# A change to a kernel

A Trainium2 kernel in raw Bass. Each change is traced through the code before it is run; then its result is given, and at the end why.

## The inputs

From the reference program:

~~~python
kernel_name = 'mk_gps_d1_gnn_r8_59c911'
~~~

The reference program's inputs, by name, type and shape:

~~~text
x: float32 [1250, 768]
src: int32 [21250]
dst: int32 [21250]
L0_gnn_norm_g: float32 [768]
L0_gnn_norm_b: float32 [768]
L0_gnn_W1: float32 [768, 768]
L0_gnn_a_src1: float32 [4, 192]
L0_gnn_a_dst1: float32 [4, 192]
L0_gnn_b1: float32 [768]
L0_gnn_W2: float32 [768, 192]
L0_gnn_a_src2: float32 [2, 96]
L0_gnn_a_dst2: float32 [2, 96]
L0_gnn_b2: float32 [192]
L0_gnn_Wu: float32 [960, 768]
L0_gnn_bu: float32 [768]
L0_mix_kqv_w: float32 [2304, 768]
L0_mix_kqv_b: float32 [2304]
L0_mix_proj_w: float32 [768, 768]
L0_mix_proj_b: float32 [768]
L0_mix_w: float32 [12, 32, 64]
L0_ffn_router_w: float32 [8, 768]
L0_ffn_w1: float32 [8, 256, 768]
L0_ffn_w2: float32 [8, 768, 256]
~~~

## The kernel

This version passes the check below. Parts that the changes do not touch are left out, as marked.

~~~python
import math
from contextlib import ExitStack
import concourse.bass as bass
from concourse import mybir
P = 128
def gps_layer(nc, x, src, dst, norm_g, norm_b, W1, a_src1, a_dst1, b1, W2, a_src2, a_dst2, b2, Wu, bu,
              kqvT, kq_b, v_b, projT, proj_b, mix_w, routerT, w1T, w2T, out):
    F32, F32R, BF16 = mybir.dt.float32, mybir.dt.float32r, mybir.dt.bfloat16
    I32, U32, U16, U8 = mybir.dt.int32, mybir.dt.uint32, mybir.dt.uint16, mybir.dt.uint8
    ALU, ACT, AX = mybir.AluOpType, mybir.ActivationFunctionType, mybir.AxisListType
    N, D = x.shape
    NT = -(-N // P)
    T = NT * P
    LAST = N - (NT - 1) * P
    KD = D // P
    HALF = D // 2
# ... lines 17 to 19 left out
    E, _, FI = w1T.shape
# ... lines 21 to 41 left out
    with ctx:
# ... lines 43 to 46 left out
        before = sb("before", [P, BW])
# ... lines 48 to 54 left out
        accb = sb("accb", [P, D])
        row_t = sb("row_t", [P, D])
        row_b = sb("row_b", [P, D])
# ... lines 58 to 63 left out
        KD_ = sb("KD", [P, 3, P])
# ... lines 65 to 82 left out
        def at(name, off, shape, dt=F32):
            return nc.alloc_sbuf_tensor_at(name, shape, dt, offset=BASE + off)
# ... lines 85 to 98 left out
        xrow = at("xrow", 61440, [P, NT, D])
# ... lines 100 to 105 left out
        M_hi, M_lo = at("M_hi", 73728, [P, 3, D], F32R), at("M_lo", 82944, [P, 3, D], F32R)
# ... lines 107 to 114 left out
        whole = [at(f"whole{i}", SL[i], [P, KD, D]) for i in range(3)]
# ... lines 116 to 140 left out
        DE = D + EM
# ... lines 142 to 152 left out
        x1 = at("x1", 61440, [P, NT, D])
        o2T = [[at(f"o2T{i}{j}", 7680 + 1024 * (2 * i + j), [C2, 2, P], F32R) for j in range(2)] for i in range(2)]
        junk_y = at("junk_y", 105472, [P, D], BF16)
        yrow = [at(f"yrow{i}", 108544 + 3072 * i, [P, D]) for i in range(4)]
        f1_all, f2_all = at("f1_all", 132512, [P, E, KD, FI]), at("f2_all", 12288, [P, E, 2, D])
        NP_ = (2 * N + E * (P - 1)) // P
# ... lines 159 to 166 left out
        mark_a, mark_m = at("mark_a", 0, [P, NM, NP_], BF16), at("mark_m", 1536, [P, NM, 2, NP_], BF16)
        mark_g = at("mark_g", 4608, [P, 2 * NT, 3, NP_], BF16)
# ... lines 169 to 181 left out
        beyond, list_f, gates, owner_f = (small(n, [P, NP_]) for n in ("beyond", "list_f", "gates", "owner_f"))
        fetch, send = small("fetch", [P, NP_], U32), at("send", 97280, [P, 2, NP_], U32)
        owner = small("owner", [P, NP_], I32)
        dm, dv, du = (small(n, [P, E]) for n in ("dm", "dv", "du"))
# ... lines 186 to 195 stand in the diff
        table = [dram(f"table{i}", (TAB + UNUSED, 1), U16) for i in range(2)]
        table_rows = [t[0:TAB, :].rearrange("(s d) o -> s (d o)", d=T) for t in table]
        key_d = dram("key_d", (GR, P))
        acc_d = dram("acc_d", (T, D))
        s_d, m_d = dram("s_d", (2 * H1 * NT, P)), dram("m_d", (H1 * 2 * NT, P))
        v_d, b1w2_d = dram("v_d", (D, D)), dram("b1w2_d", (1, WX))
        y_d = dram("y_d", (T, D))
        def row_of(d, k):
            return d.rearrange("(k t) p -> k (t p)", t=NT)[k:k + 1, :].broadcast_to([P, T])
        def sem(name):
            return ctx.enter_context(nc.semaphore(name))
# ... lines 207 to 213 left out
        hi_done = sem("hi_done")
        blank_done, consts_done, bias_done = sem("blank_done"), sem("consts_done"), sem("bias_done")
        dve_step, act_step = sem("dve_step"), sem("act_step")
# ... lines 217 to 224 stand in the diff
        xn_done, rs2_done = sem("xn_done"), sem("rs2_done")
        accb_done, q_part = sem("accb_done"), sem("q_part")
        kv_blank = sem("kv_blank")
        qn_ready, qn_hi_done, qn_done, m_hi_done = (sem(n) for n in ("qn_ready", "qn_hi_done", "qn_done", "m_hi_done"))
        wa_hi_done, wa_done, wag_done = (sem(n) for n in ("wa_hi_done", "wa_done", "wag_done"))
# ... lines 230 to 237 stand in the diff
        a_in = [sem(f"a_in{i}") for i in range(H1)]
        cnt_in = [sem(f"cnt_in{i}") for i in range(NT)]
        cnt_done, max_done = sem("cnt_done"), sem("max_done")
# ... lines 241 to 246 left out
        y_done, tables_done = sem("y_done"), sem("tables_done")
        y_out = [sem(f"y_out{i}") for i in range(4)]
        f_in = sem("f_in")
# ... lines 250 to 259 stand in the diff
        groups, order = {}, []
        def reserve(*name):
            groups[name] = (len(order) % 8, len(order) // 8)
            order.append(name)
# ... lines 264 to 290 left out
        def after_q(j):
# ... lines 292 to 295 left out
            if j in (10, 14):
                return [("D", g, (j - 10) // 4) for g in range(3)]
# ... lines 298 to 307 left out
        for hf in range(2):
            for t in range(NT):
                reserve("u", hf, t)
                if (hf, t) == (0, 1):
                    for g in range(3):
                        reserve("D", g, 2)
# ... lines 314 to 363 left out
        reserve("yT", 0, 0), reserve("yT", 0, 1)
        for a in range(NP_ + 1):
            if a < NP_:
                reserve("F", a)
            if a + 1 < NP_:
                reserve("yT", a + 1, 0), reserve("yT", a + 1, 1)
# ... lines 370 to 375 left out
            if a < NP_:
# ... lines 377 to 387 left out
        def finished(eng, *name):
            b, used = groups[name]
            eng.wait_ge(bank_full[b], used + 1)
            return bank[b]
# ... lines 392 to 403 left out
        def free(*name):
            return bank_free[groups[name][0]]
# ... lines 406 to 409 left out
        kT, qT, vT = (kqvT[:, i * D:(i + 1) * D] for i in range(3))
        LOADS = [(2, kT, 0, None), (1, kT, 1, None), (0, W1, None, None), (2, vT, None, ("b1w2",)),
                 (0, projT, None, ("wT", KD - 1, 1)), (1, qT, 0, ("k", 1, 2, KD - 1)), (2, qT, 1, ("kvt",)),
                 (0, Wu[0:D, :], 0, ("M", 2, 1)), (1, Wu[0:D, :], 1, ("q", 2, KD - 1)),
# ... lines 414 to 423 left out
        def _(sp):
# ... lines 425 to 467 left out
            sp.dma_start(row_b[:, :], v_b.broadcast_to([P, D])).then_inc(rows_in, 16)
            sp.dma_start(rw_raw[:, :, 0:E], routerT.rearrange("(k p) e -> p k e", p=P)).then_inc(router_in, 16)
            for c in range(5, NCH):
# ... lines 471 to 484 left out
                if c == 21:
# ... lines 486 to 490 left out
                    sp.dma_start(accb[:, :], bu.broadcast_to([P, D])).then_inc(rows_in, 16)
                    sp.dma_start(row_t[:, :], proj_b.broadcast_to([P, D])).then_inc(rows_in, 16)
# ... lines 493 to 520 left out
            sp.dma_start(wuo_raw[:, :, 0:D], Wu[D:, :].rearrange("(k p) n -> p k n", p=C2)).then_inc(g_in, 16)
# ... lines 522 to 527 left out
            def load_expert(w_all, w, e):
                sp.dma_start(w_all[:, e, :, :], w[e].rearrange("(k p) n -> p k n", p=P)).then_inc(f_in, 16)
# ... lines 530 to 536 left out
            for t in range(NT):
                evacuated(sp, "fin", t, 0), evacuated(sp, "fin", t, 1)
                sp.dma_start(out[t * P:t * P + rows(t), :], x1[0:rows(t), t, :]).then_inc(out_sent, 16)
            sp.wait_ge(out_sent, 16 * NT)
            for i in range(2):
                sp.wait_ge(added_out[i], 16 * NP_)
        @block.gpsimd
        def _(pool):
            nc.gpsimd.memset(zero[:, :], 0).then_inc(zero_done, 1)
            nc.gpsimd.memset(first[:, :], OFFSET).then_inc(zero_done, 1)
# ... lines 547 to 568 left out
            pool.wait_ge(zero_done, 2)
# ... lines 570 to 621 left out
            nc.gpsimd.tensor_tensor(wuo_lo[:, :, :], wuo_raw[:, :, :], wuo_hi[:, :, :].bitcast(F32), ALU.subtract).then_inc(g_split, 1)
# ... lines 623 to 634 left out
            for t in range(NT):
                pool.wait_ge(rs3_done, 1 if t in ROOTS[0] else 2)
                if t >= 4:
                    pool.wait_ge(y_out[t % 4], 16 * (t // 4))
# ... lines 639 to 641 left out
            for i in range(4):
                pool.wait_ge(y_out[i], 16 * len(range(i, NT, 4)))
# ... lines 644 to 649 left out
            def send_rows(a, hf):
                if a == 0:
                    pool.wait_ge(send_done, 1)
                    pool.wait_ge(out_sent, 16 * NT)
# ... lines 654 to 672 left out
        def split_half_hi(act, i):
            loaded(act, i)
            k = SLOT[i]
            nc.scalar.activation(w_hi[k][:, :, :], w_raw[k][:, :, :], ACT.Copy).then_inc(w_hi_done, 1)
        def split_half_lo(dve, i):
            k = SLOT[i]
            dve.wait_ge(w_hi_done, SPLITS.index(i) + 1)
            nc.vector.tensor_tensor(w_lo[k][:, :, :], w_raw[k][:, :, :], w_hi[k][:, :, :].bitcast(F32),
                                    ALU.subtract).then_inc(w_split, 1)
# ... lines 682 to 696 left out
        def transposed(b, hf):
            return b[:, 0:3 * P].rearrange("p (k t) -> p k t", k=3)
        @block.scalar
        def _(act):
# ... lines 701 to 705 left out
            def hi_part(dst_hi, src_ap, *name):
                finished(act, *name)
                nc.scalar.activation(dst_hi, src_ap, ACT.Copy).then_inc(hi_done, 1)
# ... lines 709 to 732 left out
            def w1_turned(k):
                for q in range(2):
                    b = finished(act, "wT", k, q)
                    nc.scalar.activation(w1_t[k % 2][:, 3 * q:3 * q + 3, :], transposed(b, q), ACT.Copy).then_inc(free("wT", k, q), 1)
            def v_rows(k):
# ... lines 738 to 741 left out
                for hf in range(2):
                    pair = finished(act, "V", k, hf)[:, 0:2 * WX].rearrange("p (h n) -> p h n", h=2)
                    cols = wa[:, k, :].rearrange("p (j h) -> p h j", h=H1)[:, 2 * hf:2 * hf + 2, :]
                    nc.scalar.activation(cols, pair[:, :, C1:WX], ACT.Copy).then_inc(wa_full, 1)
# ... lines 746 to 750 left out
            for j, (hf, c, m) in enumerate(K_MAIN):
# ... lines 752 to 754 left out
                if j == 2:
                    root(3, slice(8, NT))
# ... lines 757 to 768 left out
            step(nc.scalar.activation(b1w2[0:1, :], finished(act, "b1w2")[0:1, 0:WX], ACT.Copy))
# ... lines 770 to 773 left out
            for m in range(KD):
                nc.scalar.activation(G[:, m, :], finished(act, "G", m)[:, 0:MH * M], ACT.Copy).then_inc(free("G", m), 1)
            nc.scalar.activation(ks_row[:, :], finished(act, "ks")[:, 0:MH * M], ACT.Copy).then_inc(free("ks"), 1)
            step(nc.scalar.activation(KVbd[:, :, :], ones[:, :].unsqueeze(1).broadcast_to([P, KD, P]), ACT.Copy, scale=0.0))
            def mixing_blocks():
                b = finished(act, "kvt")
                pairs = b[:, 0:MH * M].rearrange("p (k f) -> p k f", k=KD)
                for q in range(2):
                    for a in range(2):
                        r, f = slice(HD * a, HD * (a + 1)), M * a
                        ins = nc.scalar.activation(KVbd[r, q:KD:2, 64 * q + f:64 * q + f + M], pairs[r, q:KD:2, f:f + M], ACT.Copy)
# ... lines 785 to 788 left out
                for a in range(4):
                    r = slice(M * a, M * (a + 1))
                    ins = nc.scalar.activation(KD_[r, :, r], sums[r, :, r], ACT.Copy)
# ... lines 792 to 796 left out
            def d_out(g, c):
                s, w = CHUNKS[c]
                i = 3 * c + g
                b = finished(act, "D", g, c)
# ... lines 801 to 804 left out
                nc.scalar.activation(Dp[i % 2][:, 0:w], b[:, 0:w], ACT.Identity, bias=eps_c[:, 0:1]).then_inc(free("D", g, c), 1)
            def qn_high(g, c):
                s, w = CHUNKS[c]
                act.wait_ge(qn_ready, 3 * c + g + 1)
                nc.scalar.activation(qn_hi[g][:, s:s + w], qpT[:, g, s:s + w], ACT.Copy).then_inc(qn_hi_done, 1)
            for j, (c, m) in enumerate(Q_MAIN):
# ... lines 811 to 819 left out
                if j == 3:
                    split_half_hi(act, Q0 + 1)
                    for g in range(3):
                        for hf in range(2):
# ... lines 824 to 826 left out
                            nc.scalar.activation(M_hi[:, g, hf * HALF:(hf + 1) * HALF], b[:, 0:HALF],
                                                 ACT.Copy).then_inc(m_hi_done, 1)
# ... lines 829 to 841 left out
            def weight_rows(hf):
                s = slice(hf * HALF, (hf + 1) * HALF)
                b = finished(act, "wb", hf)
                act.wait_ge(accb_done, 1)
                nc.scalar.activation(row_t[:, s], b[:, 0:HALF], ACT.Copy).then_inc(free("wb", hf), 1)
            def h1_out(hf, t):
                b = finished(act, "h1", hf, t)
                heads = h1[:, t, 2 * hf:2 * hf + 2, 0:SO].rearrange("p h (e c) -> p h e c", e=H2)
                nc.scalar.activation(heads[:, :, :, 0:C2], b[:, 0:HALF].rearrange("p (h e c) -> p h e c", h=2, e=H2),
                                     ACT.Copy, scale=rs2[:, t:t + 1]).then_inc(free("h1", hf, t), 1)
# ... lines 852 to 856 left out
            nc.scalar.activation(wag_hi[:, :, :], wag[:, :, :], ACT.Copy).then_inc(wa_hi_done, 1)
            split_gain_hi(act, A0)
            weight_rows(0)
            for c, (s, w) in enumerate(CHUNKS):
# ... lines 861 to 864 left out
                nc.scalar.activation(sc_row[c][:, 0:w], b[0:NS, 0:w], ACT.Copy).then_inc(free("sc", c), 1)
# ... lines 866 to 882 left out
            def rows_out(stage, k, h, row):
                for c, (s, w) in enumerate(CHUNKS):
                    b = finished(act, stage, *k, h, c)
                    nc.scalar.activation(row[:, s:s + w], b[:, 0:w], ACT.Copy).then_inc(free(stage, *k, h, c), 1)
# ... lines 887 to 908 left out
            for k in range(2):
                for m in range(2):
                    b = finished(act, "wuT", k, m)
                    nc.scalar.activation(wuoT[:, k, 3 * m:3 * m + 3, :], b[:, 0:3 * C2].rearrange("p (m c) -> p m c", m=3),
                                         ACT.Copy).then_inc(free("wuT", k, m), 1)
            nc.scalar.activation(lr[:, NT, :], finished(act, "rsum")[:, 0:EM], ACT.Copy).then_inc(free("rsum"), 1)
# ... lines 915 to 917 left out
            step(nc.scalar.activation(wuo_raw[:, :, D:DE], b[0:C2, 0:2 * EM].rearrange("p (k e) -> p k e", k=2), ACT.Copy))
            nc.scalar.sem_inc(free("wuR"), 1)
            nc.scalar.activation(wuo_hi[:, :, :], wuo_raw[:, :, :], ACT.Copy).then_inc(g_hi_done, 1)
            for t in range(NT + 1):
                if t < NT:
                    for h in range(2):
# ... lines 924 to 926 left out
                        nc.scalar.activation(x1T[i % 3][:, :, :], transposed(finished(act, "rT", t, h), h),
                                             ACT.Copy).then_inc(free("rT", t, h), 1)
                if t:
                    nc.scalar.activation(lrow[:, (t - 1) * P:t * P], finished(act, "lrT", t - 1)[0:EM, 0:P],
                                         ACT.Copy).then_inc(free("lrT", t - 1), 1)
# ... lines 932 to 934 left out
            nc.scalar.activation(lr[:, 0:NT, :], finished(act, "lr")[:, 0:NT * EM].rearrange("p (t e) -> p t e", t=NT),
                                 ACT.Copy).then_inc(free("lr"), 1)
# ... lines 937 to 947 left out
            def rows_away(t):
                act.wait_ge(y_done, t + 1)
                nc.scalar.dma_start(y_d[t * P:(t + 1) * P, :], yrow[t % 4][:, :]).then_inc(y_out[t % 4], 16)
            for t in range(NT + 1):
# ... lines 952 to 957 left out
                if t == NT - 1:
                    root(5, slice(0, 6))
            squares(NT - 1)
            root(6, slice(6, NT))
# ... lines 962 to 968 left out
                rows_away(t)
            def turned_rows(a):
                if a >= 2:
# ... lines 972 to 988 stand in the diff
            def step(ins):
                steps[0] += 1
                ins.then_inc(dve_step, 1)
                dve.wait_ge(dve_step, steps[0])
            def lo_part(dst_lo, src_ap, dst_hi, *name):
                dve.wait_ge(hi_done, hi_count[name])
                nc.vector.tensor_tensor(dst_lo, src_ap, dst_hi.bitcast(F32), ALU.subtract).then_inc(free(*name), 1)
            roots = [0]
            def inv_std_begin(mvt, tiles=slice(0, NT)):
                roots[0] += 1
                nc.vector.tensor_scalar(nt1[:, tiles], mvt[:, tiles, 1], EPS, None, ALU.add).then_inc(var_done, 1)
            def inv_std_end(rs, tiles=slice(0, NT)):
# ... lines 1001 to 1006 left out
            def inv_std(mvt, rs, tiles=slice(0, NT)):
# ... lines 1008 to 1011 left out
            def tile_stats(rows_t, t, mvt):
                nc.vector.bn_stats(stats[:, t, 0, :], rows_t[:, t, 0:HALF]).then_inc(dve_step, 1)
                nc.vector.bn_stats(stats[:, t, 1, :], rows_t[:, t, HALF:D]).then_inc(dve_step, 1)
# ... lines 1015 to 1022 left out
            nc.vector.memset(rw_raw[:, :, E:E + 1], -1.0 / D).then_inc(mean_done, 1)
# ... lines 1024 to 1033 left out
            step(nc.vector.tensor_tensor(key_off[:, :].rearrange("p (c k) -> p c k", k=KW),
                                         key[:, :].rearrange("p (c k) -> p c k", k=KW),
                                         trash_c[:, :].unsqueeze(1).broadcast_to([P, GR // KW, KW]), ALU.subtract))
            step(nc.vector.tensor_copy(iota8[:, :], iota8i[:, :]))
            def x_lo(tiles):
                for t in tiles:
                    for h in range(2):
                        s = (slice(None), slice(3 * h, 3 * h + 3), slice(t * P, (t + 1) * P))
                        lo_part(xnT[1][s], transposed(psum("xT", t, h), h), xnT[0][s], "xT", t, h)
            for tiles in SPANS:
# ... lines 1044 to 1046 left out
                inv_std(mv, rs1, slice(tiles[0], tiles[-1] + 1))
                for t in tiles:
                    nc.vector.tensor_scalar(xrow[:, t, :], xrow[:, t, :], mv[:, t, 0:1], rs1[:, t:t + 1],
                                            ALU.subtract, ALU.mult).then_inc(xn_done, 1)
# ... lines 1051 to 1053 left out
            def compare_chunk(c):
# ... lines 1055 to 1064 left out
                s = slice(c * KC, (c + 1) * KC)
# ... lines 1066 to 1104 left out
            for g in range(3):
                for hf in range(2):
                    i, s = 2 * g + hf, slice(hf * HALF, (hf + 1) * HALF)
                    dve.wait_ge(m_hi_done, i + 1)
                    nc.vector.tensor_tensor(M_lo[:, g, s], finished(dve, "M", g, hf)[:, 0:HALF], M_hi[:, g, s].bitcast(F32),
                                            ALU.subtract).then_inc(free("M", g, hf), 1)
            split_half_lo(dve, U0)
            for c, (s, w) in enumerate(CHUNKS):
                for g in range(3):
                    evacuated(dve, "D", g, c)
# ... lines 1115 to 1117 left out
                for g in range(3):
                    dve.wait_ge(qn_hi_done, 3 * c + g + 1)
                    nc.vector.tensor_tensor(qn_lo[:, g, s:s + w], qpT[:, g, s:s + w], qn_hi[g][:, s:s + w].bitcast(F32),
                                            ALU.subtract).then_inc(qn_done, 1)
# ... lines 1122 to 1142 left out
            for hf in range(2):
                for t in range(NT):
# ... lines 1145 to 1147 left out
                    if (hf, t) == (0, 2):
                        dve.wait_ge(wa_hi_done, 1)
                        nc.vector.tensor_tensor(wag_lo[:, :, :], wag[:, :, :], wag_hi[:, :, :].bitcast(F32),
                                                ALU.subtract).then_inc(wag_done, 1)
# ... lines 1152 to 1158 left out
            nc.vector.tensor_copy(ident_b[:, :], ident[:, :]).then_inc(ident_done, 1)
# ... lines 1160 to 1163 left out
            for i in range(NT):
                r = slice(i * P, (i + 1) * P)
                dve.wait_ge(cnt_in[i], 32)
                nc.vector.tensor_tensor(cnt[i][:, r], cnt[i][:, r], ident[:, :], ALU.add).then_inc(cnt_diag, 1)
            maxima = [0]
            def masked_max(pen_t, rows_a, hs, dt):
# ... lines 1170 to 1172 left out
                for h in hs:
                    if rows_a is a_row and dt == 0:
                        dve.wait_ge(a_in[h], 16)
                    ins = nc.vector.tensor_tensor_reduce(
                        out=junk_m[:, :], in0=rows_a[h][:, :], in1=pen_t[:, :], scale=1.0, scalar=-3e38,
                        op0=ALU.subtract, op1=ALU.max, accum_out=mxc[:, h, dt:dt + 1])
                    step(ins) if h != hs[-1] else ins.then_inc(max_done, 1)
            def leaky_max(heads, h, n):
# ... lines 1181 to 1184 left out
                step(nc.vector.tensor_tensor(ucol[:, h:h + n, 0, :], sc, mc, ALU.subtract))
                nc.vector.scalar_tensor_tensor(out=ucol[:, h:h + n, 1, :], in0=sc, scalar=SLOPE, in1=mc, op0=ALU.mult,
                                               op1=ALU.subtract).then_inc(m_done, 1)
# ... lines 1188 to 1265 left out
            def bias_of_layer():
                dve.wait_ge(rows_in, 112)
                step(nc.vector.tensor_tensor(row_t[:, 0:HALF], row_t[:, 0:HALF], row_t[:, HALF:D], ALU.add))
# ... lines 1269 to 1298 left out
            def root_begin(tiles):
                dve.wait_ge(sq_done, tiles[-1] + 1)
                roots[0] += 1
                s = slice(tiles[0], tiles[-1] + 1)
                nc.vector.tensor_scalar(nt1[:, s], mv3[:, s, 1], 1.0 / D, EPS, ALU.mult, ALU.add).then_inc(var_done, 1)
            def root_end(tiles):
                inv_std_end(rs2, slice(tiles[0], tiles[-1] + 1))
# ... lines 1306 to 1323 left out
            nc.vector.tensor_tensor(prob[:, :, :], prob[:, :, :], over_e(r10[:, :]), ALU.subtract).then_inc(logits_done, 1)
# ... lines 1325 to 1328 left out
            tok, iota_t, of_tile = cst[:, 138:139], cst[:, 0:NP_], cst[:, 139:LT0]
# ... lines 1330 to 1358 left out
            chosen_at = slice(0, 2 * NT)
            step(nc.vector.tensor_reduce(out=spot[:, chosen_at], in_=pick[:, :, :, :], op=ALU.add, axis=AX.X))
            def marks(s, n):
                step(nc.vector.tensor_copy(spot_i[:, s], spot[:, s]))
                step(nc.vector.tensor_scalar(spot_b[:, s], spot_i[:, s], P - 1, None, ALU.bitwise_and))
                step(nc.vector.tensor_scalar(spot_a[:, s], spot_i[:, s], 7, None, ALU.logical_shift_right))
                step(nc.vector.tensor_tensor(mark_b[:, s, :], cst_i[:, 0:P].unsqueeze(1).broadcast_to([P, n, P]),
                                             spot_b[:, s].unsqueeze(2).broadcast_to([P, n, P]), ALU.is_equal))
                step(nc.vector.tensor_tensor(mark_a[:, s, :], cst_i[:, 0:NP_].unsqueeze(1).broadcast_to([P, n, NP_]),
# ... lines 1368 to 1373 stand in the diff
            lb = finished(dve, "list")
            step(nc.vector.scalar_tensor_tensor(out=list_f[:, :], in0=lb[:, 0:NP_], scalar=float(P), in1=beyond[:, :], op0=ALU.mult, op1=ALU.add))
            step(nc.vector.tensor_tensor(list_f[:, :], list_f[:, :], lb[:, NP_:2 * NP_], ALU.add))
            nc.vector.tensor_copy(fetch[:, :], list_f[:, :]).then_inc(fetch_done, 1)
            nc.vector.sem_inc(free("list"), 1)
            step(nc.vector.tensor_tensor(ends_at[:, :, :], iota_t.unsqueeze(2).broadcast_to([P, NP_, E]),
# ... lines 1380 to 1385 stand in the diff
            step(nc.vector.tensor_tensor(dv[:, :], diagonal(place), dm[:, :], ALU.is_ge))
            step(nc.vector.tensor_tensor(dv[:, :], dv[:, :], diagonal(chosen), ALU.mult))
            step(nc.vector.tensor_scalar(dv[:, :], dv[:, :], -1.0, 1.0, ALU.mult, ALU.add))
            nc.vector.tensor_copy(outside[:, :], dv[:, :]).then_inc(outside_done, 1)
# ... lines 1390 to 1392 left out
            nc.vector.tensor_scalar(bal[:, :], b[:, 0:E], 1.0, 1.0 - 0.9, ALU.subtract, ALU.mult).then_inc(free("imp"), 1)
# ... lines 1394 to 1404 left out
            for i in range(3):
                step(nc.vector.tensor_copy(g_part[i][:, :], g2[:, :]))
                if i < 2:
                    step(nc.vector.tensor_tensor(g2[:, :], g2[:, :], g_part[i][:, :], ALU.subtract))
# ... lines 1409 to 1414 stand in the diff
            nc.vector.sem_inc(free("rank"), 1)
            step(nc.vector.tensor_scalar(du[:, :], end_of[:, :], float(P), None, ALU.mult))
            step(nc.vector.tensor_tensor(du[:, :], spot[:, dummies], du[:, :], ALU.is_lt))
            step(nc.vector.tensor_tensor(du[:, :], du[:, :], dv[:, :], ALU.mult))
# ... lines 1419 to 1426 left out
            def expert_rows(a):
                if a == 0:
                    db = finished(dve, "dlist")
                    step(nc.vector.scalar_tensor_tensor(out=list_f[:, :], in0=db[:, 0:NP_], scalar=float(P), in1=list_f[:, :],
                                                        op0=ALU.mult, op1=ALU.add))
                    step(nc.vector.tensor_tensor(list_f[:, :], list_f[:, :], db[:, NP_:2 * NP_], ALU.add))
                    step(nc.vector.tensor_scalar(send[:, 0, :], list_f[:, :], 2.0, None, ALU.mult))
                    nc.vector.tensor_scalar(send[:, 1, :], list_f[:, :], 2.0, 1.0, ALU.mult, ALU.add).then_inc(send_done, 1)
                    nc.vector.sem_inc(free("dlist"), 1)
                    gb = finished(dve, "glist")
                    step(nc.vector.tensor_reduce(out=gates[:, :], op=ALU.add, axis=AX.X,
                                                 in_=gb[:, 0:3 * NP_].rearrange("p (i a) -> p a i", i=3)))
                    nc.vector.sem_inc(free("glist"), 1)
                    dve.wait_ge(out_sent, 16 * NT)
                for hf in range(2):
                    if a >= 3:
                        dve.wait_ge(added_out[hf], 16 * (a - 2))
                    b = finished(dve, "S", a, hf)
                    ins = nc.vector.tensor_scalar(orow[a % 3][:, hf * HALF:(hf + 1) * HALF], b[:, 0:HALF], gates[:, a:a + 1], None, ALU.mult)
                    ins.then_inc(orow_done, 1)
                dve.wait_ge(orow_done, 2 * (a + 1))
# ... lines 1448 to 1457 stand in the diff
                return nc.tensor.matmul(o, l, r, start=first, stop=last)
            def mm3(o, lhs, rhs, first, last):
                mm(o, lhs[0], rhs[0], first, False)
                mm(o, lhs[0], rhs[1], False, False)
                return mm(o, lhs[1], rhs[0], False, last)
# ... lines 1463 to 1482 left out
            def k_features(j):
# ... lines 1484 to 1486 left out
                for i in range(CHUNKS[c][1] // P):
                    o = b[:, 64 * i:64 * (i + 1)]
                    mm(o, kq[j % 2][0][:, i * P:(i + 1) * P], wk[:, m, :], True, False)
                    ins = mm(o, kq[j % 2][1][:, i * P:(i + 1) * P], negk[:, :], False, True)
# ... lines 1491 to 1494 left out
            def fold_weights(k):
                evacuated(pe, "wT", k, 0), evacuated(pe, "wT", k, 1)
                for hf in range(2):
                    b = take(pe, "V", k, hf)
                    mm(b[:, 0:2 * WX], w1_t[k % 2][:, 3 * hf + 1, :], w2x[:, hf, 1:3, :].rearrange("p s n -> p (s n)"), True, False)
                    mm(b[:, 0:WX], w1_t[k % 2][:, 3 * hf, :], w2x[:, hf, 0, :], False, False)
                    mm(b[:, WX:2 * WX], w1_t[k % 2][:, 3 * hf + 2, :], w2x[:, hf, 3, :], False, True).then_inc(full("V", k, hf), 1)
            for j, (hf, c, m) in enumerate(K_MAIN):
# ... lines 1503 to 1508 left out
                for k in range(KD):
                    ins = mm3(b[:, 0:w], wt(K0 + hf, k, (m % 3) * P, P), xn(k, s, w), k == 0, k == KD - 1)
# ... lines 1511 to 1529 left out
            for f in range(2):
                for s, (k, r0, r1) in enumerate(SLOT_ROWS):
                    k = 3 * f + k
                    ins = mm(b[:, 0:WX], gb_c[:, 2, k:k + 1].broadcast_to([P, P]), w2x[:, f, s, :], f == 0 and s == 0, f == 1 and s == 3)
            ins.then_inc(full("b1w2"), 1)
            for m in range(KD):
                b = take(pe, "G", m)
                for t in range(NT):
# ... lines 1538 to 1541 left out
                    ins = mm(b[:, 0:MH * M], xrow[0:rows(t), t, m * P:(m + 1) * P], kp[0:rows(t), t, :], t == 0, t == NT - 1)
                ins.then_inc(full("G", m), 1)
            b = take(pe, "ks")
            for t in range(NT):
                ins = mm(b[:, 0:MH * M], ones[0:rows(t), :], kp[0:rows(t), t, :], t == 0, t == NT - 1)
            ins.then_inc(full("ks"), 1)
            def keys_by_values():
# ... lines 1549 to 1552 left out
                for p in range(KD):
                    o = b[:, 2 * M * p:2 * M * (p + 1)]
                    for k in range(KD):
                        mm(o, whole[SLOT[WV]][:, k, p * P:(p + 1) * P], G[:, k, 2 * M * p:2 * M * (p + 1)], k == 0, False)
                    ins = mm(o, row_b[0:1, p * P:(p + 1) * P], ks_row[0:1, 2 * M * p:2 * M * (p + 1)], False, True)
# ... lines 1558 to 1562 left out
            def mix_weights():
                evacuated(pe, "kvt")
                loaded(pe, PR)
                for g in range(3):
                    for hf in range(2):
                        b = take(pe, "M", g, hf)
                        for q in range(2):
                            ins = mm(b[:, 0:HALF], KVbd[:, 2 * g + q, :],
                                     whole[SLOT[PR]][:, 2 * g + q, hf * HALF:(hf + 1) * HALF], q == 0, q == 1)
                        ins.then_inc(full("M", g, hf), 1)
            def norms(c):
                s, w = CHUNKS[c]
                evacuated(pe, "ksT")
                for g in range(3):
                    evacuated(pe, "qf", c, g)
                    b = take(pe, "D", g, c)
                    mm(b[:, 0:w], KD_[:, g, :], qpT[:, g, s:s + w], True, True).then_inc(full("D", g, c), 1)
            def q_features(j):
# ... lines 1581 to 1584 left out
                mm(b[:, 0:w], wq[:, m, :], kq[j % 2][0][:, 0:w], m % 2 == 0, False)
                ins = mm(b[:, 0:w], negq[:, m % 2, :], kq[j % 2][1][:, 0:w], False, m % 2 == 1)
                ins.then_inc(full("qf", c, m // 2) if m % 2 else q_part, 1)
            pe.wait_ge(consts_in, 16 * N_CONST)
            for j, (c, m) in enumerate(Q_MAIN):
# ... lines 1590 to 1592 left out
                for k in range(KD):
                    ins = mm3(b[:, 0:w], wt(Q0 + m // 3, k, (m % 3) * P, P), xn(k, s, w), k == 0, k == KD - 1)
# ... lines 1595 to 1604 left out
            def bias_rows(hf):
                loaded(pe, A0 + hf)
                b = take(pe, "wb", hf)
                for k in range(KD):
                    ins = mm(b[:, 0:HALF], gb_c[:, 1, k:k + 1].broadcast_to([P, P]), w_raw[SLOT[A0 + hf]][:, k, :],
                             k == 0, k == KD - 1)
                ins.then_inc(full("wb", hf), 1)
            def score_rows():
                pe.wait_ge(wag_done, 1)
                for c, (s, w) in enumerate(CHUNKS):
                    b = take(pe, "sc", c)
                    for k in range(KD):
                        ins = mm3(b[0:NS, 0:w], [z[:, k, :] for z in (wag_hi, wag_lo)], xn(k, s, w), k == 0, k == KD - 1)
                    ins.then_inc(full("sc", c), 1)
            def score_columns():
                b = take(pe, "dot")
                for k in range(KD):
                    mm(b[:, NS * NT:NS * (NT + 1)], gb_c[:, 1, k:k + 1].broadcast_to([P, P]), wa[:, k, :], k == 0, k == KD - 1)
# ... lines 1623 to 1628 left out
            def spread_row(stage, k, h, cols):
                for c, (s, w) in enumerate(CHUNKS):
                    b = take(pe, stage, *k, h, c)
                    for t in chunk_tiles(c):
                        ins = mm(b[:, t * P - s:(t + 1) * P - s], cols[:, t:t + 1].broadcast_to([P, P]), ident[:, :], True, True)
# ... lines 1634 to 1638 left out
            def mask_tile(dt):
                if dt == 0:
                    pe.wait_ge(cnt_diag, NT)
                    pe.wait_ge(ident_done, 1)
# ... lines 1643 to 1649 left out
            for hf in range(2):
                split_done(pe, U0 + hf)
                for t in range(NT):
# ... lines 1653 to 1655 left out
                    tok = slice(t * P, (t + 1) * P)
                    b = take(pe, "u", hf, t)
                    for k in range(KD):
                        mm3(b[:, 0:HALF], xn(k, t * P, P), wt(U0 + hf, k, 0, HALF), k == 0, False)
                    for g in range(3):
                        ins = mm3(b[:, 0:HALF], [qn_hi[g][:, tok], qn_lo[:, g, tok]],
# ... lines 1662 to 1675 left out
            for hf in range(2):
                split_done(pe, A0 + hf)
                for t in range(NT):
                    b = take(pe, "h1", hf, t)
                    for k in range(KD):
                        ins = mm3(b[:, 0:HALF], xn(k, t * P, P), wt(A0 + hf, k, 0, HALF), k == 0, k == KD - 1)
# ... lines 1682 to 1716 left out
            for m in range(KD):
                ins = mm(b[:, 0:EM], ones[:, :], rw_raw[:, m, :], m == 0, m == KD - 1)
# ... lines 1719 to 1724 left out
            for k in range(2):
                for m in range(KD):
                    ins = mm(b[0:C2, k * EM:(k + 1) * EM], wuoT[:, k, m, :], rw_raw[:, m, :], m == 0, m == KD - 1)
# ... lines 1728 to 1732 left out
            for t in range(NT + 1):
# ... lines 1734 to 1737 left out
                if t:
                    evacuated(pe, "rT", t - 1, 0), evacuated(pe, "rT", t - 1, 1)
                    b = take(pe, "lrT", t - 1)
                    for m in range(KD):
                        ins = mm(b[0:EM, 0:P], rw_raw[:, m, :], x1T[(2 * (t - 1) + m // 3) % 3][:, m % 3, :], m == 0, m == KD - 1)
# ... lines 1743 to 1754 left out
            for t in range(NT + 1):
                if t < NT:
                    transposes(("o2T", t), lambda j: o2[:, t, j * C2:(j + 1) * C2], 2, C2)
                if t:
                    evacuated(pe, "o2T", t - 1)
                    for hf in range(2):
                        b = take(pe, "fin", t - 1, hf)
                        w = HALF + hf * EM
                        for k in range(2):
                            ins = mm3(b[:, 0:w], [z[:, k, :] for z in o2T[(t - 1) % 2]],
# ... lines 1765 to 1769 left out
            mm(b[:, 0:(NT - 1) * E], tri[:, :], chosen[:, 0:NT - 1, :].rearrange("p t e -> p (t e)"), True, False)
            mm(b[:, (NT - 1) * E:NT * E], tri[0:LAST, :], chosen[0:LAST, NT - 1, :], False, False)
            for d in range(1, NT):
                mm(b[:, d * E:NT * E], ones_b[:, :], chosen[:, 0:NT - d, :].rearrange("p t e -> p (t e)"), False, False)
            for t in range(NT):
                ins = mm(b[:, NT * E:(NT + 1) * E], ones_b[0:rows(t), :], chosen[0:rows(t), t, :], False, t == NT - 1)
# ... lines 1776 to 1778 left out
            for t in range(NT):
                ins = mm(b[:, 0:E], ones[0:rows(t), :], prob[0:rows(t), t, :], t == 0, t == NT - 1)
            ins.then_inc(full("imp"), 1)
            def by_place(name, of, where, width):
                b = take(pe, name)
                for j, i in enumerate(where):
                    r = rows(i % NT) if i < 2 * NT else P
                    ins = mm(b[:, 0:width], mark_b[0:r, i, :], of[0:r, i, :, :].rearrange("p c a -> p (c a)"), j == 0, j == len(where) - 1)
                ins.then_inc(full(name), 1)
            pe.wait_ge(marks_done, 1)
            by_place("list", mark_m, range(2 * NT), 2 * NP_)
            def turn_rows(a):
                pe.wait_ge(got[a % 3], 16 * (a // 3 + 1))
                for h in range(2):
                    transposes(("yT", a, h), lambda j: ygot[a % 3][:, (3 * h + j) * P:(3 * h + j + 1) * P], 3)
            def expert_of(a):
                return pe.value_load(owner[0:1, a:a + 1], min_val=0, max_val=E - 1)
            turn_rows(0)
            pe.wait_ge(owner_done, 1)
            pe.wait_ge(f_in, 16 * 2 * E)
            e_of = {}
            for a in range(NP_ + 1):
# ... lines 1801 to 1809 stand in the diff
                if a == 0:
                    pe.wait_ge(outside_done, 1)
                    b = take(pe, "rank")
                    mm(b[:, 0:E], tri[:, :], outside[:, :], True, True).then_inc(full("rank"), 1)
                if a == 1:
                    pe.wait_ge(marks_done, 2)
                    by_place("dlist", mark_m, range(2 * NT, NM), 2 * NP_)
                    pe.wait_ge(gate_done, 3)
                    by_place("glist", mark_g, range(2 * NT), 3 * NP_)
                if a:
                    evacuated(pe, "hT", a - 1)
                    for hf in range(2):
                        b = take(pe, "S", a - 1, hf)
                        for m in range(2):
                            ins = mm(b[:, 0:HALF], hgT[(a - 1) % 2][:, m, :],
                                     f2_all[:, bass.DynSlice(e_of[a - 1], 1), m, hf * HALF:(hf + 1) * HALF], m == 0, m == 1)
                        ins.then_inc(full("S", a - 1, hf), 1)
                if a < NP_:
                    evacuated(pe, "F", a)
# ... lines 1829 to 1866 left out
~~~

## The check

Each version is built for the chip and then run in the instruction-level simulator with its race detector on. The run must end, and the outputs must be finite and agree with the reference within bounds. A version can fail by a data race, a semaphore race, a deadlock, NaN or inf, wrong values, a read of memory that it has not written, or a refusal by the build. The simulator fills memory that was never written with NaN and refuses most reads of bytes that still belong to an earlier tile.

## Change 1, to the kernel above

~~~diff
--- before.py
+++ after.py
@@ -186,10 +186,13 @@
         outside = small("outside", [P, E], BF16)
         ends_at = at("ends_at", 94848, [P, NP_, E])
         ygot = [at(f"ygot{i}", 120832 + 3072 * i, [P, D]) for i in range(3)]
-        ygT = [at(f"ygT{i}", (181664, 105472)[i], [P, KD, P]) for i in range(2)]
         hrow = [at(f"hrow{i}", (184736, 130048)[i], [P, FI]) for i in range(2)]
         hgT = [at(f"hgT{i}", (131072, 96256)[i], [P, 2, P]) for i in range(2)]
-        orow = [at(f"orow{i}", 61440 + 3072 * i, [P, D]) for i in range(3)]
+        ygT_hi = [at(f"ygT_hi{i}", (181664, 105472)[i], [P, KD, P], F32R) for i in range(2)]
+        ygT_lo = [at(f"ygT_lo{i}", 61440 + 3072 * i, [P, KD, P], F32R) for i in range(2)]
+        orow = [at(f"orow{i}", 67584 + 3072 * i, [P, D]) for i in range(3)]
+        own_hi = [at(f"own_hi{i}", (108544, 76800)[i], [P, KD, FI], F32R) for i in range(2)]
+        own_lo = [at(f"own_lo{i}", (114688, 82944)[i], [P, KD, FI], F32R) for i in range(2)]
         bank = [ctx.enter_context(nc.psum_tensor(f"bank{i}", [P, 512], F32)) for i in range(8)]
         def dram(name, shape, dt=F32):
             return nc.dram_tensor(name, shape, dt).ap()
@@ -217,8 +220,7 @@
         key_done, key_out = sem("key_done"), sem("key_out")
         keyrow_in = [sem(f"keyrow_in{i}") for i in range(KR)]
         match_done, slots_done = sem("match_done"), sem("slots_done")
-        zero_done, wv_free = sem("zero_done"), sem("wv_free")
-        kv_zero = sem("kv_zero")
+        zero_done = sem("zero_done")
         table_zeroed = [sem(f"table_zeroed{i}") for i in range(2)]
         scattered = [sem(f"scattered{i}") for i in range(2)]
         var_done, sqrt_done = sem("var_done"), sem("sqrt_done")
@@ -230,8 +232,7 @@
         w2x_blank, w2x_in, w2x_done = (sem(n) for n in ("w2x_blank", "w2x_in", "w2x_done"))
         wa_full, b1w2_out = sem("wa_full"), sem("b1w2_out")
         v_out = [sem(f"v_out{i}") for i in range(2)]
-        bias2_done = sem("bias2_done")
-        ident_done, cnt_diag, sc_done = sem("ident_done"), sem("cnt_diag"), sem("sc_done")
+        ident_done, cnt_diag = sem("ident_done"), sem("cnt_diag")
         u_in = [sem(f"u_in{i}") for i in range(UR)]
         u_out = [sem(f"u_out{i}") for i in range(UR)]
         dots_done, s_out = sem("dots_done"), sem("s_out")
@@ -250,10 +251,11 @@
         logits_done = sem("logits_done")
         gain_done = sem("gain_done")
         soft_exp, prob_done, chosen_done = sem("soft_exp"), sem("prob_done"), sem("chosen_done")
-        spots_done, mark_b_done, marks_done = sem("spots_done"), sem("mark_b_done"), sem("marks_done")
+        marks_done = sem("marks_done")
         fetch_done, owner_done, outside_done = sem("fetch_done"), sem("owner_done"), sem("outside_done")
-        dummy_done, gate_done, send_done = sem("dummy_done"), sem("gate_done"), sem("send_done")
+        gate_done, send_done = sem("gate_done"), sem("send_done")
         got = [sem(f"got{i}") for i in range(3)]
+        y_hi_done, own_hi_done, own_done = sem("y_hi_done"), sem("own_hi_done"), sem("own_done")
         orow_done = sem("orow_done")
         added_out = [sem(f"added_out{i}") for i in range(2)]
         out_sent = sem("out_sent")
@@ -972,17 +974,32 @@
                     finished(act, "F", a - 2)
                 for h in range(2):
                     b = finished(act, "yT", a, h)
-                    nc.scalar.activation(ygT[a % 2][:, 3 * h:3 * h + 3, :], transposed(b, h), ACT.Copy).then_inc(free("yT", a, h), 1)
+                    nc.scalar.activation(ygT_hi[a % 2][:, 3 * h:3 * h + 3, :], transposed(b, h), ACT.Copy).then_inc(y_hi_done, 1)
+            def own_weights(a):
+                if a >= 2:
+                    finished(act, "F", a - 2)
+                e = act.value_load(owner[0:1, a:a + 1], min_val=0, max_val=E - 1)
+                nc.scalar.activation(own_hi[a % 2][:, :, :].rearrange("p k n -> p (k n)"),
+                                     f1_all[:, bass.DynSlice(e, 1), :, :].rearrange("p o k n -> p (o k n)"), ACT.Copy).then_inc(own_hi_done, 1)
             def silu(a):
                 if a >= 2:
                     finished(act, "hT", a - 2)
                 b = finished(act, "F", a)
                 nc.scalar.activation(hrow[a % 2][:, :], b[:, 0:FI], ACT.Silu).then_inc(free("F", a), 1)
+            act.wait_ge(owner_done, 1)
+            act.wait_ge(f_in, 16 * 2 * E)
+            for i in range(4):
+                act.wait_ge(y_out[i], 16 * len(range(i, NT, 4)))
+            own_weights(0)
             turned_rows(0)
+            act.wait_ge(out_sent, 16 * NT)
+            own_weights(1)
             for a in range(NP_):
                 silu(a)
                 if a + 1 < NP_:
                     turned_rows(a + 1)
+                if a + 2 < NP_:
+                    own_weights(a + 2)
         @block.vector
         def _(dve):
             steps = [0]
@@ -1368,6 +1385,21 @@
                                              spot_a[:, s].unsqueeze(2).broadcast_to([P, n, NP_]), ALU.is_equal))
                 step(nc.vector.tensor_tensor(mark_m[:, s, 0, :], mark_a[:, s, :], of_tile[:, s].unsqueeze(2).broadcast_to([P, n, NP_]), ALU.mult))
                 nc.vector.tensor_scalar(mark_m[:, s, 1, :], mark_a[:, s, :], tok, None, ALU.mult).then_inc(marks_done, 1)
+            def low_rows(a):
+                if a >= 2:
+                    finished(dve, "F", a - 2)
+                for h in range(2):
+                    b = finished(dve, "yT", a, h)
+                    dve.wait_ge(y_hi_done, 2 * a + h + 1)
+                    s = slice(3 * h, 3 * h + 3)
+                    nc.vector.tensor_tensor(ygT_lo[a % 2][:, s, :], transposed(b, h), ygT_hi[a % 2][:, s, :].bitcast(F32),
+                                            ALU.subtract).then_inc(free("yT", a, h), 1)
+            def own_low(a):
+                e = dve.value_load(owner[0:1, a:a + 1], min_val=0, max_val=E - 1)
+                dve.wait_ge(own_hi_done, a + 1)
+                nc.vector.tensor_tensor(own_lo[a % 2][:, :, :].rearrange("p k n -> p (k n)"),
+                                        f1_all[:, bass.DynSlice(e, 1), :, :].rearrange("p o k n -> p (o k n)"),
+                                        own_hi[a % 2][:, :, :].rearrange("p k n -> p (k n)").bitcast(F32), ALU.subtract).then_inc(own_done, 1)
             marks(chosen_at, 2 * NT)
             step(nc.vector.tensor_tensor(end_of[:, :], base_of[:, :], tiles_of[:, :], ALU.add))
             step(nc.vector.tensor_scalar(beyond[:, :], iota_t, end_of[:, E - 1:E], tok, ALU.is_ge, ALU.mult))
@@ -1380,6 +1412,8 @@
                                          end_of[:, :].unsqueeze(1).broadcast_to([P, NP_, E]), ALU.is_ge))
             step(nc.vector.tensor_reduce(out=owner_f[:, :], in_=ends_at[:, :, :], op=ALU.add, axis=AX.X))
             nc.vector.tensor_scalar(owner[:, :], owner_f[:, :], float(E - 1), None, ALU.min).then_inc(owner_done, 1)
+            dve.wait_ge(owner_done, 1)
+            own_low(0)
             def diagonal(v):
                 return v.rearrange("p t e -> p (t e)")[:, 0:E * (E + 1):E + 1]
             step(nc.vector.tensor_scalar(dm[:, :], end_of[:, :], float(P), -float(P), ALU.mult, ALU.add))
@@ -1409,6 +1443,9 @@
                 ins = nc.vector.tensor_tensor(mark_g[:, :, i, :], mark_a[:, chosen_at, :],
                                               g_part[i][:, :].unsqueeze(2).broadcast_to([P, 2 * NT, NP_]), ALU.mult)
                 ins.then_inc(gate_done, 1)
+            dve.wait_ge(out_sent, 16 * NT)
+            low_rows(0)
+            own_low(1)
             rb = finished(dve, "rank")
             dummies = slice(2 * NT, NM)
             step(nc.vector.tensor_tensor(spot[:, dummies], rb[:, 0:E], used_of[:, :], ALU.add))
@@ -1448,10 +1485,14 @@
                 for hf in range(2):
                     nc.vector.sem_inc(free("S", a, hf), 1)
             for a in range(NP_ + 1):
+                if a + 1 < NP_:
+                    low_rows(a + 1)
                 if a:
                     expert_rows(a - 1)
                 if a < NP_:
                     turned_hidden(a)
+                if a + 2 < NP_:
+                    own_low(a + 2)
         @block.tensor
         def _(pe):
             def mm(o, l, r, first, last):
@@ -1801,9 +1842,11 @@
                 if a < NP_:
                     e_of[a] = expert_of(a)
                     evacuated(pe, "yT", a, 0), evacuated(pe, "yT", a, 1)
+                    pe.wait_ge(own_done, a + 1)
                     b = take(pe, "F", a)
                     for k in range(KD):
-                        ins = mm(b[:, 0:FI], ygT[a % 2][:, k, :], f1_all[:, bass.DynSlice(e_of[a], 1), k, :], k == 0, k == KD - 1)
+                        ins = mm3(b[:, 0:FI], [z[a % 2][:, k, :] for z in (ygT_hi, ygT_lo)],
+                                  [z[a % 2][:, k, :] for z in (own_hi, own_lo)], k == 0, k == KD - 1)
                     ins.then_inc(full("F", a), 1)
                 if a + 1 < NP_:
                     turn_rows(a + 1)
~~~

### Trace

1. The diff, hunk by hunk.
 - Allocations: `ygT` becomes `ygT_hi` at the same addresses. New `ygT_lo`, `own_hi` and `own_lo`, all F32R. `orow` moves from 61440 to 67584.
 - Three hunks delete `wv_free`, `kv_zero`, `bias2_done`, `sc_done`, `spots_done`, `mark_b_done`, `dummy_done`, and add `y_hi_done`, `own_hi_done`, `own_done`.
 - Scalar: `turned_rows` now increments `y_hi_done` instead of freeing the bank. `own_weights` and waits on `owner_done`, `f_in`, `y_out`, `out_sent` are added.
 - Vector: `low_rows` (which now frees "yT") and `own_low`, with calls at four places.
 - Tensor: waits on `own_done`, and `mm3` replaces `mm` for "F".

2. Sizes. `yrow` steps by 3072 bytes, so D=768, KD=6, HALF=384. `hgT` has two blocks of 128, so FI=256. `f1_all` runs from 132512 to 181664, 49152 bytes = 8 × 6144, so E=8.
 - own_hi[0] = 108544..114688 and own_lo[0] = 114688..120832. Together these are exactly `yrow0..3`; `ygot` starts at 120832.
 - ygT_lo = 61440..67584, orow = 67584..76800, own_hi[1] = 76800..82944, own_lo[1] = 82944..89088.
 - The second group lies over `x1` (from 61440); `ends_at` begins at 94848, `send` at 97280, `hgT1` at 96256. The new buffers overlap none of these, nor each other. Lines 159 to 181 are partly left out, so other tenants cannot be listed.

3. Could own_hi[0] overwrite a `yrow` still being sent? The Scalar queue waits `y_out[i]` at 16 × the number of tiles for each i, the full total, so every store has landed. The Pool's writes precede those stores through `y_done`. The first `own_low(0)` waits `own_hi_done` 1, so own_lo[0] inherits that order.

4. Could the second group overwrite `x1` before it is stored? `own_weights(1)` follows `act.wait_ge(out_sent, 16 * NT)`; `low_rows(0)` follows the same wait on Vector; `own_low(1)` comes after it. `orow` is first written in `expert_rows(0)`, later still. Pool readers of `x1` finished before `y_out` was met. No open access remains among the printed ones.

5. Who writes the new reads? `owner` is written by Vector with `then_inc(owner_done, 1)`. Scalar and Vector both wait for 1 before any `value_load`, Vector's own read included. `f1_all` is loaded under `f_in`; Scalar waits 256, and Vector's read follows `own_hi_done`. That chain orders Vector without its own `f_in` wait.

6. Operand rules. The slice `[P,1,6,256]` flattens to 1536 contiguous elements: the o step is 1536, k is 256, n is 1. `own_low` has two SBUF inputs, both starting at partition 0, so the quadrant hazard of the Trainium skill's VectorE page does not arise. `low_rows` has one PSUM input and one SBUF input; the PSUM page allows at most one from PSUM. Both matmul operands are F32R, written as F32R by Scalar and Vector, as `M_hi`/`M_lo` are. Output is 256 columns, inside a bank.

7. Scalar and Vector both read the "yT" bank now. Do they collide? For a=0: Scalar reads h=0, count 1; Vector waits `2*a+h+1` = 1. For h=1 it waits 2. For a=5, h=1 it waits 12, which only Scalar's twelfth read reaches. The Trainium skill's PSUM page makes even read against read a collision, and this semaphore serializes them. Vector frees the bank, after both reads, so a later tensor write is ordered after both. One free per reservation remains.

8. Buffer reuse with a=2. `turned_rows(2)` waits "F",0 before writing ygT_hi[0]. Its readers are F(0) and `low_rows(0)`, and F(0) itself waited for Vector's free. `own_weights(2)` waits "F",0; F(0) waited `own_done` 1, so `own_low(0)` has finished reading own_hi[0]. `own_low(2)` waits `own_hi_done` 3, raised after Scalar saw F(0), so own_lo[0] is free. `low_rows(2)` waits "F",0 directly. The same holds at the last trip with a−2.

9. Deadlock before the loop? Vector: `own_low(0)` needs Scalar's `own_weights(0)`, which needs `owner_done` (already raised), loads, and `y_out`. Scalar then needs yT(0), whose tensor transposes need the gather after `fetch_done`, raised earlier. Vector's `low_rows(0)` frees yT(0), and `own_done` is 1, so F(0) runs. `own_low(1)` needs `own_weights(1)` after `out_sent`. Does `out_sent` need a later Vector action? "fin" also carries the router columns (`w = HALF + hf * EM`), so it precedes the routing. The tensor queue issues "rank" in trip 0 after F(0) and yT(1); Vector asks for "rank" only after `own_low(1)`. No cycle.

10. Loop, trip 0. Vector: `low_rows(1)`, `turned_hidden(0)`, `own_low(2)`. Scalar: `silu(0)`, `turned_rows(1)`, `own_weights(2)`. Tensor has issued F(0) and yT(1) before hT(0). All advance.
 Trip 1: Vector waits yT(2) before serving dlist, glist and S(0). Tensor issues F(1), then yT(2), then dlist, glist, S(0), so it does not need them first. F(1) needs `own_done` 2 and yT(1) freed, both past.

11. Banks. With "rank" and hT(0) in trip 0, though lines 370 to 387 are partly left out, yT(2) would fall on the banks of yT(0), already freed. Steadily there are six reservations a trip, so yT(a+1,0) reuses hT(a−2) and yT(a+1,1) reuses F(a−1). Vector freed the first in trip a−2 and Scalar frees the second in `silu(a-1)`. Middle trips therefore move.
 The last trip a=NP_−1 skips `low_rows` and `own_low`; at a=NP_ only `expert_rows` remains. Scalar's guards match in count.

12. Pool refills `ygot` in lines left out. A wait there on "yT" being freed, if there is one, would now follow Vector. Tensor already placed yT(a+1) before S(a−1), so Vector's new order adds no dependence of the gather upon a later send.

13. Deleted semaphores: no printed line waits on or increments any of the seven. Left-out lines cannot be checked for them.

14. Values: hi·hi + hi·lo + lo·hi drops only lo·lo, a tiny term. `mm3` sets start only with k==0's first product and stop on the last, so accumulation is whole.

15. Weighing: no printed line shows a fault. The riskiest new access is own_hi[0]/own_lo[0] on top of `yrow`, closed by `act.wait_ge(y_out[i], 16 * len(range(i, NT, 4)))`; next is own_hi[1] over `x1`, closed by the `out_sent` wait. What remains uncertain is an unseen tenant of the reused bytes. The forecast is a pass.

Verdict before the run: it passes the check (chance of passing: 86 in 100).

### Result

The version passed the check.

## Why change 1 passed

A near version failed with a data race:

~~~text
RaceCondition: Single-core race (core 0)
WRITE(ygT_lo0_226) without proper synchronization with prior op READ(x1_165) that updates out_sent to 16, but this WRITE only waited on out_sent >= 0. The prior op is SDMA packets on HWDGE queue of SP (qSPDynamicHW) engines 0,1,2,3,4,5,6,7,8,9,10,11,12,13,14,15 (#166 on engine 0).
Prior Instruction I-498 :  SP DMACopy wait:S[bank_free5]>=36 out=[dt.float32@out_set:[[768, 128], [1, 768]]] in=[dt.float32@x1_165_set:[[7680, 128], [1, 768]]] queue=qSPDynamicHW mode=Copy oob_is_err=True cce_op=AluOpType.bypass single_packet=False ant_dge_precooked=True  update:S[out_sent]+=16
[cut]
~~~

From that version to this one:

~~~diff
--- before.py
+++ after.py
@@ -1444,4 +1444,5 @@
                                               g_part[i][:, :].unsqueeze(2).broadcast_to([P, 2 * NT, NP_]), ALU.mult)
                 ins.then_inc(gate_done, 1)
+            dve.wait_ge(out_sent, 16 * NT)
             low_rows(0)
             own_low(1)
~~~

The change could most easily have broken at `low_rows(0)`. It writes `ygT_lo[0]` at 61440, and 61440 to 64512 is also tile 0 of `x1`. The SP queue may still be storing that tile with `sp.dma_start(out[t * P:t * P + rows(t), :], x1[0:rows(t), t, :]).then_inc(out_sent, 16)`.

The wait `dve.wait_ge(out_sent, 16 * NT)` just before `low_rows(0)` keeps it right. The message gives `x1` a pitch of 7680 elements, so NT is 7680 / 768 = 10 and the wait is for 160, the completion of all ten stores.

The near version lacks only that line. Its message names the pair: `WRITE(ygT_lo0_226)` against `READ(x1_165)`, stored by I-498, where the write "only waited on out_sent >= 0".

The other new tenants of `x1` are ordered separately. `own_weights(1)` follows Scalar's own `act.wait_ge(out_sent, 16 * NT)`. `own_low(1)` waits for `own_hi_done` 2, which comes after that. `ygT_lo[1]` is first written in `low_rows(1)`, later in the Vector queue than `own_low(1)`, and `orow` is written after the wait in `expert_rows(0)`. Scalar's wait does not cover `low_rows(0)`: from Scalar that call needs only `y_hi_done`, which `turned_rows(0)` raises before Scalar's wait.

The rule comes from the message: here the write must follow a wait on the semaphore that the DMA raises, this engine's own or another's passed on by a semaphore raised after that wait. The DMA page says likewise that only the full count means all data has landed. How the near version would end on a chip was not run.

The trace in hindsight. Step 4 decided it: "`low_rows(0)` follows the same wait on Vector" is the line that separates the two versions. Step 15 ranked `own_hi[0]`/`own_lo[0]` over `yrow` first and `own_hi[1]` over `x1` second; the near version broke at `ygT_lo0` over `x1`, which step 4 had closed.

The addresses, E=8, the `f_in` wait of 256, the `y_hi_done` value 12 and the bank arithmetic of step 11 recount.

Steps 2, 9, 11, 12 and 13 rested partly on left-out lines: other tenants, the place of "fin" before the routing, the reservation order, the `ygot` refill and uses of the deleted semaphores. For the run checked, the pass leaves no race, deadlock or build refusal there.

To carry over. When a change places new buffers over one that a DMA is still storing, check for each engine's first write there that this engine has itself met the store's full count, or follows a semaphore raised after that wait; another engine's wait does not cover a write that depends only on what that engine did earlier.
